# A change to a kernel

A Trainium2 kernel in raw Bass. Each change is traced through the code before it is run; then its result is given, and at the end why.

## The inputs

The reference program's inputs, by name, type and shape:

~~~text
x: float32 [4, 1024, 256]
ctx_1024: float32 [4, 77, 256]
L0_ffn_gate_w: float32 [16, 256]
L0_ffn_gate_b: float32 [16]
L0_ffn_We1: float32 [16, 256, 128]
L0_ffn_be1: float32 [16, 128]
L0_ffn_We2: float32 [16, 128, 256]
L0_ffn_be2: float32 [16, 256]
L0_ffn_We3: float32 [16, 256, 128]
L0_ffn_be3: float32 [16, 128]
L0_ffn_ws1: float32 [256, 256]
L0_ffn_bs1: float32 [256]
L0_ffn_ws2: float32 [256, 256]
L0_ffn_bs2: float32 [256]
L0_ffn_ws3: float32 [256, 256]
L0_ffn_bs3: float32 [256]
~~~

## The kernel

This version passes the check below. Parts that the changes do not touch are left out, as marked.

~~~python
import concourse.bass as bass
from concourse import mybir
ALU = mybir.AluOpType
ACT = mybir.ActivationFunctionType
AX = mybir.AxisListType
# ... lines 6 to 11 stand in the diff
CTX = 77
KC = D // P
CH = S // QUAD
# ... lines 15 to 17 left out
NT = (CTX + LANES - 1) // 2
# ... lines 19 to 21 left out
BACK = 64
PICK = 7
KR = BACK + NT
RUN = CH * (CTX + 1)
SEG = CH * (NT + LANES)
TILES = B * S // P
TOK = B * S
E = 16
G = 4
I = 128
MS = 2
# ... lines 33 to 39 stand in the diff
PW = 3 * B * XW // PICK
DUMP = 2 * TOK
# ... lines 42 to 45 left out
GT = 8
LAG = 2
# ... lines 48 to 50 left out
def build(nc, x, ctx, gate_w, gate_b, we1, be1, we2, be2, we3, be3, ws1, bs1, ws2, bs2, ws3, bs3, out):
# ... lines 52 to 54 left out
        return nc.alloc_psum_tensor(name, shape, dt)
    def sem(name):
# ... lines 57 to 67 stand in the diff
    def place(name, shape, dt=F32, at=None):
        cursor = top if at is None else at
        off = cursor[0]
        cursor[0] = off + size(shape, dt)
        assert cursor[0] <= nc.sbuf_usable_end, (name, cursor[0])
        return nc.alloc_sbuf_tensor_at(name, shape, dt, offset=off)
    ident = place("ident", [P, P])
# ... lines 75 to 77 left out
    sm = place("sm", [P, 10, CH])
# ... lines 79 to 87 left out
    xk = place("xk", [P, TILES, XW])
    w13_at = top[0]
    w13 = place("w13", [P, KC, E, WD])
    w2_at = top[0]
    w2 = place("w2", [P, E, WD])
    cost = place("cost", [P, CTX, CH], at=[w2_at])
    sw1 = place("sw1", [P, KC, MS * I])
    sw3 = place("sw3", [P, KC, MS * I])
    sw2 = place("sw2", [P, MS, D])
    sb1 = place("sb1", [P, MS])
# ... lines 98 to 104 stand in the diff
    ids = place("ids", [P, TILES])
    slot = place("slot", [P, 2, TILES], I32)
    wt = place("wt", [P, 2, TILES])
    etab = place("etab", [P, SLOT_TILES], I32)
    first_row = place("first_row", [P, E])
    lanes = place("lanes", [P, 8])
    landed = place("landed", [P, 8], I32)
    fill_row = place("fill_row", [P, E], I32)
    idx = place("idx", [P, 8], I32)
# ... lines 114 to 117 left out
    ctx_mean = place("ctx_mean", [CTX, B])
    low = top[0]
# ... lines 120 to 126 stand in the diff
    split_row = (split_at - r_at) // (4 * W)
    M = place("M", [P, NT, W])
    cst = place("cst", [P, NT, W])
    f_at = top[0]
    F = place("F", [P, NT, W])
    v_at = top[0]
    V = place("V", [P, NT + 1, W], BF16)
    A = place("A", [P, NT + 1, W], BF16)
    raw_at = top[0]
    raw = place("raw", [P, 2, NT, CH])
    xT = place("xT", [P, 2, KC, 4, P])
# ... lines 138 to 146 stand in the diff
    pick = place("pick", [CTX, KR], BF16, at=[pick_at])
    assert pick_at + size([CTX, KR], BF16) <= raw_at
    inv = place("inv", [P, CTX, CH], at=[f_at])
    rest = place("rest", [P, CTX, CH], at=[m_at])
    cursor = [low]
# ... lines 152 to 174 left out
    gw = place("gw", [E, D], at=[m_at + 8192])
    mask = place("mask", [P, 2, NT, CH], BF16, at=[r_at])
    maskU = place("maskU", [P, KR, CH], BF16, at=[raw_at])
    maskT = place("maskT", [KR, TILES, P], BF16, at=[m_at])
    cursor = [low]
# ... lines 180 to 182 left out
    score, t1, t2, t3 = (place(n, [P, GT, E], at=cursor) for n in ("score", "t1", "t2", "t3"))
    gs, gk, gp = (place(n, [P, GT, G], at=cursor) for n in ("gs", "gk", "gp"))
# ... lines 185 to 211 stand in the diff
    silu_at = cursor[0]
    silu = place("silu", [P, 2, MS, 512], at=cursor)
    assert cursor[0] <= front_end, (cursor[0], front_end)
# ... lines 215 to 222 stand in the diff
    back = [place(f"back{g}", [P, 4, 2, D], at=cursor) for g in range(2)]
    assert cursor[0] <= prev_at
    back += [place("back2", [P, 4, 2, D], at=[low]), place("back3", [P, 4, 2, D], at=[r_at])]
    assert low + size([P, 4, 2, D], F32) <= r_at
    cursor = [w13_at]
    back += [place(f"back{g}", [P, 4, 2, D], at=cursor) for g in range(4, 8)]
    psT = [[ps(f"psT{h}{c}", [P, 4, P]) for c in range(KC)] for h in range(2)]
    psD = [ps(f"psD{h}", [P, 4, P]) for h in range(2)]
    psC = [ps(f"psC{i}", [P, 512]) for i in range(2)]
    psA = [psC[c][:, 0:B * CTX] for c in range(KC)]
    psM = psD[1][:, :, :].rearrange("p a b -> p (a b)")[:, 0:B * CTX]
    psS = psC[0][:, 384:384 + CTX]
    psG = psC[0][:, 464:464 + E]
    psW = psD[0][:, 0, 0:KC * E].rearrange("p (c e) -> p c e", c=KC)
    psQ = psC[1][0:CTX, 0:B * E].rearrange("i (b e) -> i b e", b=B)
    psL = psD[0][:, :, :].rearrange("p a b -> p (a b)").rearrange("p (t e) -> p t e", e=E)
# ... lines 239 to 245 stand in the diff
    def ys(u):
        return (ys_near, ys_far)[u % 8 // 4][:, u % 4, :]
    spare = psD[0][:, :, :].rearrange("p a b -> p (a b)")
# ... lines 249 to 258 left out
    def live(i, c):
        return not isinstance(i, int) or 0 <= 8 * i + c < SLOT_TILES
    def head(i, c):
        return isinstance(i, int) and 8 * i + c < 0
# ... lines 263 to 329 left out
    biases_loaded = sem("biases_loaded")
    expert_weights_loaded = sem("expert_weights_loaded")
    filled = sem("filled")
    fill_ready = sem("fill_ready")
# ... lines 334 to 347 left out
    ids_staged = sem("ids_staged")
# ... lines 349 to 364 left out
    x_gated = sem("x_gated")
# ... lines 366 to 378 stand in the diff
    silu_done = sem("silu_done")
# ... lines 380 to 385 left out
    etab_ready = sem("etab_ready")
    shared_small = sem("shared_small")
    tail_in = [sem(f"tail_in{i}") for i in range(8)]
# ... lines 389 to 394 stand in the diff
    passed = sem("passed")
# ... lines 396 to 400 left out
    def ends_out(b, lo, hi):
        at = PAD + b * (QUAD * RUN - PAD) + CH * lo
        dst = bass.AP(tensor=cost_skew.tensor, offset=at, ap=[[RUN, QUAD], [HALF + 2 * PAD * b, 2], [1, (hi - lo) * CH]])
# ... lines 404 to 427 left out
        return bass.AP(tensor=t, offset=lo * CH, ap=[[CTX * CH, P], [(CTX - hi - lo) * CH, 2], [1, (hi - lo) * CH]])
    with nc.Block() as block:
        @block.sync
        def _(sp):
            sp.dma_start(ctx_sb[:, :, :], ctx.rearrange("b i d -> i b d")).then_inc(ctx_loaded, 16)
            for g in range(4):
                sp.dma_start(xk[:, 8 * g:8 * g + 8, 0:D], x_rows[:, 8 * g:8 * g + 8, :]).then_inc(x_loaded[g], 16)
# ... lines 435 to 468 left out
            sp.dma_start(gb[:, :], gate_b.partition_broadcast(P)).then_inc(shared_small, 16)
# ... lines 470 to 476 stand in the diff
                sp.dma_start(mask_skew[:, :, lo:hi, :].rearrange("p s t k -> p s (t k)"),
                             mask[:, :, lo:hi, :].rearrange("p s t k -> p s (t k)")).then_inc(mask_out, 16)
                for rows in MASK_READS:
                    if rows[0] == lo:
                        sp.wait_ge(mask_out, 16 * (part + 1))
                        for h in range(2 if lo else 1):
                            for b in range(B):
                                sp.dma_start(*mask_rows(b, h, *rows)).then_inc(mask_in, 16)
            sp_row = [sp.alloc_register(f"sp_row{u}") for u in range(8)]
            sp.wait_ge(fill_rows_ready, 1)
# ... lines 487 to 502 stand in the diff
            sp.wait_ge(spare_filled, 16 * SPARE_TILES)
            sp.wait_ge(filled, 16 * E)
            sp.wait_ge(scattered[0], 32 * (GT - LAG) * (TILES // GT))
            sp.wait_ge(scattered[1], 32 * LAG * (TILES // GT))
            for u in range(8):
                load_slots(0, u)
            with sp.Fori(1, SLOT_TILES // 8) as i:
                for u in range(8):
                    load_later(i, u)
            for u in range(SLOT_TILES % 8):
# ... lines 513 to 520 left out
            sp.wait_ge(h_ready, 2 * EARLY)
            for g in range(4):
                load_results(g)
            sp.wait_ge(y_done, SLOT_TILES)
            for g in range(4, 8):
                load_results(g)
            for g in range(7):
                sp.wait_ge(combined, g + 1)
                sp.dma_start(out_rows[:, 4 * g:4 * g + 4, :], xk[:, 4 * g:4 * g + 4, 0:D]).then_inc(out_done, 16)
            for j in range(2):
                sp.wait_ge(z_used, 2 * 7 + j + 1)
                sp.dma_start(out_rows[:, 28 + 2 * j:30 + 2 * j, :], xk[:, 28 + 2 * j:30 + 2 * j, 0:D]).then_inc(out_done, 16)
            for u in range(8):
                sp.wait_ge(res_out[u], 16 * len(range(u, SLOT_TILES, 8)))
            sp.wait_ge(out_done, 16 * 9)
        @block.gpsimd
        def _(pool):
            pool.memset(zeros[:, :], 0.0).then_inc(zeros_ready, 1)
            pool.memset(ident[:, :], 0.0).then_inc(pool_step, 1)
            pool.memset(ones[:, :], 1.0)
            pool.memset(eps[:, :], EPS)
            pool.memset(tiny[:, :], 1e-30).then_inc(fill_ready, 1)
            pool.memset(mean_w[:, :], 1.0 / D).then_inc(const_ready, 1)
            pool.wait_ge(pool_step, 1)
            pool.affine_select(out=ident[:, :], in_=ident[:, :], compare_op=ALU.not_equal, fill=1.0, base=0,
                               pattern=[[-1, P]], channel_multiplier=1).then_inc(const_ready, 1)
# ... lines 547 to 551 left out
            pool.affine_select(out=before[:, :], in_=before[:, :], compare_op=ALU.is_gt, fill=0.0, base=0,
                               pattern=[[1, P]], channel_multiplier=-1).then_inc(const_ready, 1)
            pool.affine_select(out=low_e[:, :, :], in_=low_e[:, :, :], compare_op=ALU.is_gt, fill=0.0, base=0,
                               pattern=[[1, G], [-1, G]], channel_multiplier=0).then_inc(const_ready, 1)
# ... lines 556 to 559 left out
            pool.iota(first_row[:, :], [[RG, E]], base=0, channel_multiplier=0,
                      allow_small_or_imprecise_dtypes=True).then_inc(const_ready, 1)
            for n, (lo, each) in enumerate(((0, TOK // (P // 2)), (P // 2, P // (P // 2)))):
                pool.wait_ge(const_ready, 7 + n)
                pool.iota(base_e[lo:lo + P // 2, :], [[each, E]], base=0, channel_multiplier=0,
                          allow_small_or_imprecise_dtypes=True).then_inc(const_ready, 1)
            pool.wait_ge(const_ready, 9)
            pool.iota(ids[:, :], [[2, TILES]], base=0, channel_multiplier=2 * TILES,
# ... lines 568 to 575 stand in the diff
            pool.tensor_copy(ctx_rest[:, :, :], ctx_sb[:, :, :])
            pool.tensor_copy(ctx_split[:, 0, :, 0:D], ctx_sb[:, :, :]).then_inc(split_step, 1)
# ... lines 578 to 588 left out
            for lo, hi, base, step in ((0, BACK, 0, -1), (BACK, KR, 1 - CTX, 1)):
                pool.affine_select(out=pick[:, lo:hi], in_=pick[:, lo:hi], compare_op=ALU.not_equal, fill=1.0, base=base,
                                   pattern=[[step, hi - lo]], channel_multiplier=1).then_inc(pick_ready, 1)
# ... lines 592 to 607 left out
            pool.iota(tile_no[:, :], [[1, SLOT_TILES]], base=0, channel_multiplier=0,
                      allow_small_or_imprecise_dtypes=True).then_inc(tables_ready, 1)
# ... lines 610 to 615 stand in the diff
            h_by = {9: 1, 28: 4, 42: 6, 47: 7, 48: 8, 54: 9, 56: 10, 62: 11}
            z_by = {19: 1, 34: 3, 35: 4, 50: 5, 51: 6, 58: 7, 60: 8}
# ... lines 618 to 624 stand in the diff
                        pool.wait_ge(gathered, gathered_by[k])
                    if k in turned_by:
# ... lines 627 to 629 left out
                    if k in h_by:
                        pool.wait_ge(h_ready, h_by[k])
# ... lines 632 to 639 stand in the diff
                    ins = pool.tensor_scalar(diag[:, w, u, :], ident[:, :], wt[:, w, TILES - 4 + u:TILES - 3 + u], None,
                                             ALU.mult)
            ins.then_inc(diag_ready, 1)
            def send(i, u):
                pool.wait_ge(y_read, 8 * i + u + 1)
                if not isinstance(i, int) or 8 * i + u + 4 <= SLOT_TILES:
                    pool.wait_ge(h_done, 8 * i + u + 4)
                pool.sem_inc(passed, 1)
                pool.indirect_dma_start(
                    out=results, out_offset=bass.IndirectOffsetOnAxis(ap=idx[:, u:u + 1], axis=0),
# ... lines 650 to 657 left out
        def _(act):
# ... lines 659 to 661 left out
            for c in range(KC):
                act.activation(ctxT[:, c, :, :].rearrange("p b i -> p (b i)"), psA[c], ACT.Copy,
                               scale=2.0).then_inc(ctxT_ready, 1)
# ... lines 665 to 674 left out
            def inverse_std(h):
                s = slice(CH // 2 * h, CH // 2 * (h + 1))
                act.wait_ge(var_ready, h + 1)
                act.activation(sm[:, 3, s], sm[:, 2, s], ACT.Ln).then_inc(log_ready, 1)
                act.wait_ge(log_ready, h + 1)
                act.activation(sm[:, 1, s], sm[:, 3, s], ACT.Exp, scale=-0.5).then_inc(std_ready, 1)
            def scaled(n):
                act.wait_ge(dist_ready, n + 1)
                act.wait_ge(norm_ready, n // 4 + 1)
                for k in range(4 * n, 4 * n + 4):
                    ins = act.activation(cost[:, :, k], psD[n % 2][:, k % 4, 0:CTX], ACT.Identity,
                                         scale=sm[:, 1, k:k + 1], bias=sm[:, 9, k:k + 1])
# ... lines 687 to 689 left out
            act.activation(gwT[:, :, :], psW, ACT.Copy).then_inc(gate_ready, 1)
            copy_turned(1)
            act.wait_ge(aa_spread, 1)
            act.activation(aa_row[:, :], psS, ACT.Copy).then_inc(row_ready, 1)
# ... lines 694 to 701 left out
            for part in range(len(PARTS)):
# ... lines 703 to 707 left out
                act.activation(r, c, ACT.Ln, bias=tiny[:, :]).then_inc(logged, 1)
                act.wait_ge(logged, part + 1)
                act.activation(r, r, ACT.Exp, scale=-0.5).then_inc(inverted, 1)
            def skewed(part):
                lo, hi = PARTS[part]
                act.wait_ge(cost_in[part], 32)
                act.activation(cst[:, lo:hi, 1:W].rearrange("p t (s k) -> p t s k", s=2),
                               raw[:, :, lo:hi, :].rearrange("p s t k -> p t s k"), ACT.Copy).then_inc(cst_ready, 1)
# ... lines 716 to 722 left out
            def mean_rows(lo, hi):
                for T in range(lo, hi):
                    if T >= 2:
                        act.wait_ge(x_mean_step, T - 1)
                    act.activation(psC[0][:, T % 2 * D:T % 2 * D + D], xk[:, T, 0:D], ACT.Copy, scale=-1.0 / D,
                                   accum_out=xk[:, T, XM:XW]).then_inc(x_mean_step, 1)
# ... lines 729 to 736 left out
            act.activation(ctx_sb[:, :, 0:E], psQ, ACT.Copy, scale=-0.5).then_inc(ctx_gate_read, 1)
# ... lines 738 to 742 left out
            for n in range(PICK):
                act.wait_ge(ctx_picked, n + 1)
                act.activation(ctx_parts[:, :, :, :].rearrange("r s b d -> r (s b d)")[:, PW * n:PW * n + PW],
                               psC[n % 2][0:KR, 0:PW], ACT.Copy).then_inc(picks_copied, 1)
# ... lines 747 to 751 left out
            act.activation(xk[:, :, D:XM], psL, ACT.Copy).then_inc(x_gate_ready, 1)
# ... lines 753 to 755 left out
            act.activation(minus[:, :], ident[:, :], ACT.Copy, scale=-1.0).then_inc(minus_ready, 1)
            act.activation(bs2_rows[0:1, :], bs2b[0:1, :], ACT.Copy)
            act.activation(bs2_part[:, 0, :], bs2b[:, :], ACT.Copy).then_inc(bs2_step, 1)
            act.wait_ge(bs2_left, 1)
            act.activation(bs2_rows[QUAD:QUAD + 1, :], psB[QUAD:QUAD + 1, :], ACT.Copy)
            act.activation(bs2_part[:, 1, :], psB, ACT.Copy).then_inc(bs2_step, 1)
            act.wait_ge(bs2_left, 2)
            act.activation(bs2_rows[2 * QUAD:2 * QUAD + 1, :], psB[2 * QUAD:2 * QUAD + 1, :],
                           ACT.Copy).then_inc(bs2_split, 1)
# ... lines 765 to 767 left out
            def mask_turns(g):
                act.wait_ge(mask_turned, g + 1)
                act.activation(maskT[:, GT * g + 4:GT * g + 8, :].rearrange("i t p -> i (t p)"),
# ... lines 771 to 777 stand in the diff
                act.activation(x2T[:, n // 2, :, lo:lo + 2 * P],
# ... lines 779 to 786 stand in the diff
            def shared_silu_half(g, m):
                act.wait_ge(h_ready, 2 * g + m + 1)
                if g >= 2:
                    act.wait_ge(z_ready, 2 * (g if g == 6 else g - 1))
                act.activation(silu[:, silu_half(g), m, :], psT[m][0][:, :, :].rearrange("p a b -> p (a b)"), ACT.Silu,
                               bias=sb1[:, m:m + 1]).then_inc(silu_ready, 1)
            def squares(*Ts):
                for T in Ts:
# ... lines 795 to 799 left out
                    act.activation(square[:, T % 2, :], xk[:, T, 0:D], ACT.Square, bias=xk[:, T, XM:XW],
                                   accum_out=sm[:, 2, T:T + 1]).then_inc(squared2, 1)
# ... lines 802 to 805 left out
            for g in range(TILES // GT):
# ... lines 807 to 809 left out
                act.activation(sm[:, 3, s], sm[:, 2, s], ACT.Ln, scale=1.0 / D, bias=eps[:, :]).then_inc(log2_ready, 1)
                act.wait_ge(log2_ready, g + 1)
                act.activation(sm[:, 1, s], sm[:, 3, s], ACT.Exp, scale=-0.5).then_inc(std2_ready, 1)
                squares(n, n + 1)
                exponentials(g)
                for pair in range(GT // 2):
# ... lines 816 to 824 stand in the diff
                else:
# ... lines 826 to 836 left out
            def act_step_of(i, c):
                q = 8 * i + c
                if live(i, c + 2):
# ... lines 840 to 842 left out
                    if not head(i, c - 2):
# ... lines 844 to 852 stand in the diff
                    if not head(i, c - 2):
                        act.wait_ge(gated, q - 1)
                    act.activation(sg[:, c % 2, :], psH[c % 4][:, 0:P], ACT.Silu,
                                   bias=w13f[:, bass.ds(e + D, 1)]).then_inc(silu_done, 1)
            act.wait_ge(etab_ready, 1)
            act.wait_ge(expert_weights_loaded, 112)
            pipeline(act, act_step_of)
            def scale_rows(g, *ws):
                act.wait_ge(tail_in[g], 16)
                for w in ws:
                    for T in range(4 * g, 4 * g + 4):
                        ins = act.activation(back[g][:, T % 4, w, :], back[g][:, T % 4, w, :], ACT.Copy,
                                             scale=wt[:, w, T:T + 1])
# ... lines 866 to 871 left out
            for u in range(4, 8):
                act.wait_ge(res_out[u], 16 * len(range(u, SLOT_TILES, 8)))
# ... lines 874 to 879 left out
        def _(pe):
            pe.wait_ge(const_ready, 2)
            pe.wait_ge(ctx_loaded, 16)
            for c in range(KC):
                for b in range(B):
                    mm = pe.transpose(psC[c][:, b * CTX:(b + 1) * CTX], ctx_sb[:, b, c * P:(c + 1) * P],
                                      ident[0:CTX, 0:CTX])
            mm.then_inc(ctx_turned, 1)
            pe.wait_ge(weights_loaded, 16)
            for c in range(KC):
                mm = pe.transpose(psW[:, c, :], gw[:, c * P:(c + 1) * P], ident[0:E, 0:E])
            mm.then_inc(gate_turned, 1)
            def centre():
                pe.wait_ge(ctxT_ready, KC)
                for c in range(KC):
                    mm = pe.matmul(psM, mean_w[:, :], ctxT[:, c, :, :].rearrange("p b i -> p (b i)"),
                                   start=(c == 0), stop=(c == KC - 1))
                mm.then_inc(mean_spread, 1)
                pe.wait_ge(squares_ready, KC)
                for b in range(B):
                    for c in range(KC):
                        mm = pe.matmul(psS[QUAD * b:QUAD * b + QUAD, :], ones[:, :], ctx_sq[:, c, b, :],
                                       start=(c == 0), stop=(c == KC - 1))
                mm.then_inc(aa_spread, 1)
# ... lines 904 to 907 left out
            def turn(n):
# ... lines 909 to 912 left out
                for c in range(KC):
                    for k in range(4):
                        mm = pe.transpose(psT[h][c][:, k, :], xk[:, 4 * n + k, c * P:(c + 1) * P], ident[:, :])
                mm.then_inc(turned, 1)
            def distances(n):
# ... lines 918 to 924 left out
                for k in range(4):
                    for b in range(B):
                        for c in range(KC):
                            mm = pe.matmul(psD[h][QUAD * b:QUAD * b + QUAD, k, 0:CTX],
                                           xT[:, h, c, k, QUAD * b:QUAD * b + QUAD], ctxT[:, c, b, :],
                                           start=(c == 0), stop=(c == KC - 1))
                mm.then_inc(dist_ready, 1)
# ... lines 932 to 939 left out
            for c in range(KC):
                mm = pe.matmul(psG, mean_w[:, :], gwT[:, c, :], start=(c == 0), stop=(c == KC - 1))
            mm.then_inc(gate_mean, 1)
            pe.wait_ge(gate_centred, 1)
            for b in range(B):
                for c in range(KC):
                    mm = pe.matmul(psQ[:, b, :], ctxT[:, c, b, :], gwT[:, c, :], start=(c == 0), stop=(c == KC - 1))
            mm.then_inc(ctx_gated, 1)
            def turn_nat(n):
                if n >= 2:
                    pe.wait_ge(nat_copied, n - 1)
                for c in range(KC):
                    for k in range(4):
                        mm = pe.transpose(psT[n % 2][c][:, k, :], xk[:, 4 * n + k, c * P:(c + 1) * P], ident[:, :])
                mm.then_inc(nat_turned, 1)
            def gate(n):
                pe.wait_ge(nat_copied, n + 1)
                for k in range(4):
                    for c in range(KC):
                        mm = pe.matmul(psL[:, 4 * n + k, :], xT[:, n % 2, c, k, :], gwT[:, c, :],
                                       start=(c == 0), stop=(c == KC - 1))
                mm.then_inc(x_gated, 1)
# ... lines 962 to 995 left out
            def turn_mask(T):
                dst = turned_bank(T // GT, T % GT // 4)[:, T % 4 * P:(T % 4 + 1) * P]
                pe.transpose(dst[0:BACK, :], maskU[:, 0:BACK, T], identb[:, :])
                mm = pe.transpose(dst[BACK:KR, :], maskU[:, BACK:KR, CH - 1 - T], identb[:, :])
                if T % GT == GT - 1:
                    mm.then_inc(mask_turned, 1)
            for T in range(2 * GT):
                turn_mask(T)
            def gather(T):
# ... lines 1005 to 1014 left out
                for part in range(3):
                    for b in range(B):
                        mm = pe.matmul(bank[QUAD * b:QUAD * b + QUAD, :], maskT[:, T, QUAD * b:QUAD * b + QUAD],
# ... lines 1018 to 1029 stand in the diff
                out_ = psR[:, GT * g:GT * g + GT, :]
                pe.matmul(out_, before[:, :], ohb[:, GT * g:GT * g + GT, :], start=True, stop=False)
                pe.matmul(out_, onesb[:, :], base_e[:, :].unsqueeze(1).to_broadcast([P, GT, E]), start=False, stop=False)
                if g:
                    pe.matmul(out_, onesb[:, :], prevb[:, g, :].unsqueeze(1).to_broadcast([P, GT, E]),
                              start=False, stop=False)
                for t in range(GT - 1):
                    later = GT - 1 - t
                    mm = pe.matmul(psR[:, GT * g + t + 1:GT * g + GT, :], onesb[:, :],
                                   ohb[:, GT * g + t, :].unsqueeze(1).to_broadcast([P, later, E]),
                                   start=False, stop=(t == GT - 2))
                mm.then_inc(ranked, 1)
            def shared_h_part(g, m, w):
# ... lines 1043 to 1051 left out
                for c in range(KC):
                    mm = pe.matmul(psT[m][w][:, :, :].rearrange("p a b -> p (a b)"),
                                   (sw1, sw3)[w][:, c, m * P:(m + 1) * P], x2T[:, g, c, :],
                                   start=(c == 0), stop=(c == KC - 1))
                if w:
                    mm.then_inc(h_ready, 1)
# ... lines 1058 to 1060 left out
            def shared_z_tile(g, j, u):
# ... lines 1062 to 1071 left out
                for m in range(MS):
                    mm = pe.matmul(z, silu[:, silu_half(g), m, (2 * j + u) * P:(2 * j + u + 1) * P], sw2[:, m, :],
                                   start=False, stop=(g < 7 and m == MS - 1))
                if g == 7:
# ... lines 1076 to 1078 left out
                    for w in range(2):
                        mm = pe.matmul(z, diag[:, w, 2 * j + u, :], back[7][:, 2 * j + u, w, :],
                                       start=False, stop=(w == 1))
                if u:
                    mm.then_inc(z_ready, 1)
# ... lines 1084 to 1131 left out
            pe.matmul(psN, onesb[:, :], prevb[:, TILES // GT, :], start=True, stop=True).then_inc(counted, 1)
            pe.wait_ge(x2T_ready, TILES // 2)
            warm_up(4, psD[0])
            for g in range(TILES // GT - 1, EARLY + AHEAD):
                shared_h(g, 0)
                shared_h(g, 1)
                shared_z(g - 1)
# ... lines 1139 to 1154 stand in the diff
                        pe.wait_ge(gated, q - 3)
# ... lines 1156 to 1162 stand in the diff
                if live(i, c - 2):
                    e = expert(pe, pe_expert, c - 2)
                    pe.wait_ge(gated, q - 1)
                    if not head(i, c - 4):
                        pe.wait_ge(y_read, q - 3)
                    pe.matmul(psY[c % 2], hgT[:, (c - 2) % 4, :], w2f[:, bass.ds(e, D)],
                              start=True, stop=True).then_inc(y_done, 1)
            pe.wait_ge(etab_ready, 1)
# ... lines 1171 to 1175 left out
            pe.wait_ge(y_read, SLOT_TILES)
# ... lines 1177 to 1182 left out
        def _(dve):
# ... lines 1184 to 1193 left out
            def variance(s, ready):
# ... lines 1195 to 1200 left out
                dve.tensor_scalar(sm[:, 2, s], sm[:, 6, s], 1.0 / D, EPS, ALU.mult, ALU.add).then_inc(ready, 1)
# ... lines 1202 to 1214 left out
            def norms(h):
# ... lines 1216 to 1220 left out
                dve.tensor_tensor(sm[:, 9, s], sm[:, 6, s], t, ALU.mult).then_inc(norm_ready, 1)
# ... lines 1222 to 1229 left out
            dve.tensor_copy(identb[:, :], ident[:, :]).then_inc(parts_ready, 1)
# ... lines 1231 to 1404 left out
            def take(*Ts):
                for T in Ts:
# ... lines 1407 to 1409 left out
                    dve.tensor_tensor(xk[:, T, :], gather_bank(T), xk[:, T, :], ALU.add).then_inc(x2_ready, 1)
# ... lines 1411 to 1419 left out
            def shared_add(g):
                for j in range(2):
                    n = 2 * g + j
                    dve.wait_ge(z_ready, n + 1)
                    pair = xk[:, 2 * n:2 * n + 2, 0:D]
# ... lines 1425 to 1483 left out
            def weigh(g):
                s = slice(GT * g, GT * g + GT)
                link(dve.tensor_tensor(prod_w[:, :, :, :], orig[:, s, :].unsqueeze(1).to_broadcast([P, 2, GT, E]),
                                       oh[:, :, s, :], ALU.mult))
                return dve.tensor_reduce(wt[:, :, s], prod_w[:, :, :, :], AX.X, ALU.add)
            def place_rows(g):
# ... lines 1490 to 1492 left out
                link(dve.tensor_tensor(prod_s[:, :, :, :], psR[:, s, :].unsqueeze(1).to_broadcast(two), oh[:, :, s, :],
                                       ALU.mult))
# ... lines 1495 to 1501 stand in the diff
            dve.wait_ge(x_gate_ready, 1)
# ... lines 1503 to 1506 left out
            for g in range(TILES // GT):
# ... lines 1508 to 1516 left out
                dve.tensor_tensor(sm[:, 4, s], xk[:, s, XM], sm[:, 1, s], ALU.mult).then_inc(norm2_ready, 1)
# ... lines 1518 to 1548 left out
            dve.tensor_scalar(jump[:, :], te[:, :], -float(P), float(RG), ALU.mult, ALU.add)
            link(dve.tensor_tensor_scan(tend[:, :], one_e[:, :], te[:, :], 0.0, ALU.mult, ALU.add))
# ... lines 1551 to 1556 stand in the diff
            shared_act_half(TILES // GT - 1, 0)
            link(dve.tensor_reduce(tmp[:, 0:SLOT_TILES], passed_e[:, :, :], AX.X, ALU.add))
            shared_act_half(TILES // GT - 1, 1)
            dve.tensor_scalar(etab[:, :], tmp[:, 0:SLOT_TILES], float(E - 1), float(WD), ALU.min, ALU.mult)
# ... lines 1561 to 1567 stand in the diff
            for g in range(TILES // GT, EARLY + AHEAD):
                shared_act_half(g, 0)
# ... lines 1570 to 1572 left out
            def dve_step_of(i, c):
                q = 8 * i + c
                if live(i, c - 3):
# ... lines 1576 to 1580 left out
                    dve.tensor_tensor(ys(r), psY[r % 2], b2f[:, bass.ds(e, D)],
                                      ALU.add).then_inc(y_read, 1)
                if live(i, c + 2):
# ... lines 1584 to 1586 left out
                    if not head(i, c - 2):
                        dve.wait_ge(h_done, q - 1)
# ... lines 1589 to 1599 stand in the diff
                        dve.wait_ge(y_done, q - 3)
# ... lines 1601 to 1607 stand in the diff
            parts_of = (0, 2, 4, 6, 8, 9, 10)
            def combine(g, w):
                rows = xk[:, 4 * g:4 * g + 4, 0:D]
                if g in whole or (g and w):
                    dve.wait_ge(scaled_rows, parts_of[g] - 1 + w)
                    ins = dve.tensor_tensor(rows, back[g][:, :, w, :], rows, ALU.add)
# ... lines 1614 to 1623 left out
            def shared_add_half(g, j):
                n = 2 * g + j
                dve.wait_ge(z_ready, n + 1)
                pair = xk[:, 2 * n:2 * n + 2, 0:D]
# ... lines 1628 to 1670 left out
~~~

## The check

Each version is built for the chip and then run in the instruction-level simulator with its race detector on. The run must end, and the outputs must be finite and agree with the reference within bounds. A version can fail by a data race, a semaphore race, a deadlock, NaN or inf, wrong values, a read of memory that it has not written, or a refusal by the build. The simulator fills memory that was never written with NaN and refuses most reads of bytes that still belong to an earlier tile.

## Change 1, to the kernel above

~~~diff
--- before.py
+++ after.py
@@ -6,6 +6,7 @@
 F32 = mybir.dt.float32
 BF16 = mybir.dt.bfloat16
 I32 = mybir.dt.int32
+U16 = mybir.dt.uint16
 P = 128
 QUAD = 32
 B, S, D = 4, 1024, 256
@@ -33,7 +34,8 @@
 SLOT_TILES = (2 * TOK + E * (P - 1)) // P
 SPARE_TILES = 16
 RG = TOK + P
-ROW = D + 2
+HALF_ROW = D + 16
+ROW = HALF_ROW
 WD = D + 2
 XW = D + E + 1
 XM = D + E
@@ -57,11 +59,12 @@
         return nc.alloc_semaphore(name)
     cost_skew = nc.dram_tensor("cost_skew", (2 * P * RUN + 4 * LANES * CH,), F32, kind="Internal").ap()
     mask_skew = nc.dram_tensor("mask_skew", (P, 2, NT + LANES, CH), BF16, kind="Internal").ap()
-    slot_rows = nc.dram_tensor("slot_rows", (E * RG + SPARE_TILES * P, ROW), F32, kind="Internal").ap()
+    slot_rows = nc.dram_tensor("slot_rows", (2 * (E * RG + SPARE_TILES * P), HALF_ROW), U16, kind="Internal").ap()
     results = nc.dram_tensor("results", (DUMP, D), F32, kind="Internal").ap()
+    slot_pairs = slot_rows.rearrange("(s h) q -> s (h q)", h=2)
     top = [(nc.sbuf_base + 63) // 64 * 64]
     def size(shape, dt):
-        n = 2 if dt is BF16 else 4
+        n = 2 if dt in (BF16, U16) else 4
         for k in shape[1:]:
             n *= k
         return (n + 31) // 32 * 32
@@ -98,7 +101,7 @@
     sb3 = place("sb3", [P, MS])
     gwT = place("gwT", [P, KC, E])
     gb = place("gb", [P, E])
-    fill = place("fill", [P, ROW])
+    fill = place("fill", [P, 2 * HALF_ROW], U16)
     before = place("before", [P, P], BF16)
     onesb = place("onesb", [P, P], BF16)
     base_e = place("base_e", [P, E], BF16)
@@ -120,7 +123,7 @@
     ends = place("ends", [P, 2, NT, CH])
     r_at = top[0]
     R = place("R", [P, NT + 1, W])
-    top[0] = r_at + 13504
+    top[0] = r_at + 12224
     m_at = top[0]
     split_at = m_at - size([CTX, 3, B, XW], BF16)
     ctx_split = place("ctx_split", [CTX, 3, B, XW], BF16, at=[split_at])
@@ -138,9 +141,9 @@
     ctx_sb = place("ctx_sb", [CTX, B, D])
     ctx_rest = place("ctx_rest", [CTX, B, D])
     ctxT = place("ctxT", [P, KC, B, CTX])
-    top[0] = max(top[0], m_at + 82336)
+    aa_row = place("aa_row", [P, CTX])
+    top[0] = max(top[0], m_at + 83968)
     front_end = top[0]
-    aa_row = place("aa_row", [P, CTX])
     ctx_parts = place("ctx_parts", [KR, 3, B, XW], BF16)
     root = place("root", [P, CTX, CH], at=[v_at])
     pick_at = v_at + size([P, CTX, CH], F32)
@@ -185,27 +188,30 @@
     r1, r2 = (place(n, [P, GT], at=cursor) for n in ("r1", "r2"))
     slotf = place("slotf", [P, 2, GT], at=cursor)
     te, tend, one_e, jump = (place(n, [P, E], at=cursor) for n in ("te", "tend", "one_e", "jump"))
+    tile_no = place("tile_no", [P, SLOT_TILES], at=cursor)
+    tile_row = place("tile_row", [P, SLOT_TILES], at=cursor)
+    rowtab = place("rowtab", [P, SLOT_TILES], I32, at=cursor)
+    rowf = place("rowf", [P, SLOT_TILES], at=cursor)
+    prevb = place("prevb", [P, TILES // GT + 1, E], BF16, at=cursor)
     assert cursor[0] <= r_at
     jumps = place("jumps", [P, SLOT_TILES, E], at=[low])
     cursor = [r_at]
     prod_s, prod_w = (place(n, [P, 2, GT, E], at=cursor) for n in ("prod_s", "prod_w"))
+    norm_at = cursor[0]
     passed_e = place("passed_e", [P, SLOT_TILES, E], at=cursor)
+    norm = place("norm", [P, 4, D], at=[norm_at])
     tmp = place("tmp", [P, 512], at=cursor)
     square = tmp[:, :].rearrange("p (two d) -> p two d", two=2)
-    tile_no = place("tile_no", [P, SLOT_TILES], at=cursor)
-    tile_row = place("tile_row", [P, SLOT_TILES], at=cursor)
     sg = place("sg", [P, 2, P], at=cursor)
     hgT = place("hgT", [P, 4, P], at=cursor)
-    rowtab = place("rowtab", [P, SLOT_TILES], I32, at=cursor)
-    rowf = place("rowf", [P, SLOT_TILES], at=cursor)
     assert cursor[0] <= m_at
     w_now = place("w_now", [P, 4, KC, 2 * I], at=[m_at])
     assert size([P, 4, KC, 2 * I], F32) <= size([KR, TILES, P], BF16)
     cursor = [m_at + size([KR, TILES, P], BF16)]
     stage_at = cursor[0]
-    stage = place("stage", [P, TILES, ROW], at=cursor)
+    stage = place("stage", [P, TILES, 2, HALF_ROW], U16, at=cursor)
+    stage_ids = stage[:, :, 0, D:D + 4].bitcast(F32)
     prev_at = cursor[0]
-    prevb = place("prevb", [P, TILES // GT + 1, E], BF16, at=cursor)
     x2T_at = cursor[0]
     x2T = place("x2T", [P, TOK // 512, KC, 512], at=cursor)
     diag = place("diag", [P, 2, 4, P], at=[x2T_at + 4 * size([P, KC, 512], F32)])
@@ -215,8 +221,8 @@
     ys_far = place("ys_far", [P, 4, D], at=[silu_at])
     b2 = place("b2", [P, E, WD], at=[prev_at])
     cursor = [stage_at]
-    xs = place("xs", [P, 8, ROW], at=cursor)
-    xsT = place("xsT", [P, 4, KC, P], at=cursor)
+    xsT = place("xsT", [P, 8, KC, P], at=cursor)
+    slot_ids = place("slot_ids", [P, 8, 2], at=cursor)
     ys_near = place("ys_near", [P, 4, D], at=cursor)
     assert cursor[0] <= prev_at
     cursor = [cursor[0]]
@@ -239,7 +245,6 @@
     psR = psD[1][:, :, :].rearrange("p a b -> p (a b)").rearrange("p (t e) -> p t e", e=E)
     psN = psC[0][:, 0:E]
     psB = psC[1][:, 0:D]
-    psX = [psD[h][:, 0:2, :].rearrange("p a b -> p (a b)") for h in range(2)]
     psH = [psT[0][h][:, 0:2, :].rearrange("p a b -> p (a b)") for h in range(2)] + [psC[h][:, 0:2 * P] for h in range(2)]
     psY = [psT[1][h][:, 0:2, :].rearrange("p a b -> p (a b)") for h in range(2)]
     psZ = [[psT[1][j][:, :, :].rearrange("p a b -> p (a b)") for j in range(2)], [psC[j][:, :] for j in range(2)]]
@@ -366,13 +371,13 @@
     x_gate_ready = sem("x_gate_ready")
     spare_filled = sem("spare_filled")
     staged = sem("staged")
+    normed = sem("normed")
+    row_pads = sem("row_pads")
     h_ready = sem("h_ready")
     silu_ready = sem("silu_ready")
     act_ready = sem("act_ready")
     z_ready = sem("z_ready")
     z_used = sem("z_used")
-    x_turned = sem("x_turned")
-    xT_copied = sem("xT_copied")
     h_done = sem("h_done")
     w_act = sem("w_act")
     w_dve = sem("w_dve")
@@ -389,6 +394,7 @@
     scattered = [sem(f"scattered{late}") for late in range(2)]
     split_step = sem("split_step")
     xs_loaded = [sem(f"xs_loaded{i}") for i in range(8)]
+    ids_loaded = [sem(f"ids_loaded{i}") for i in range(8)]
     res_out = [sem(f"res_out{i}") for i in range(8)]
     zeros_ready = sem("zeros_ready")
     bs2_loaded = sem("bs2_loaded")
@@ -470,7 +476,7 @@
             sp.dma_start(bs2b[:, :], bs2.partition_broadcast(P)).then_inc(bs2_loaded, 16)
             sp.wait_ge(fill_ready, 3)
             for n in range(SPARE_TILES):
-                sp.dma_start(slot_rows[E * RG + n * P:E * RG + (n + 1) * P, :], fill[:, :]).then_inc(spare_filled, 16)
+                sp.dma_start(slot_pairs[E * RG + n * P:E * RG + (n + 1) * P, :], fill[:, :]).then_inc(spare_filled, 16)
             for part, lo in enumerate(MASK_CUTS):
                 hi = NT if part == 0 else MASK_CUTS[part - 1]
                 sp.wait_ge(mask_ready, part + 1)
@@ -487,16 +493,21 @@
             for e in range(E):
                 sp.reg_load(sp_row[e % 4], fill_row[0:1, e:e + 1])
                 at = sp.snap(sp_row[e % 4], min_val=e * RG, max_val=e * RG + TOK)
-                sp.dma_start(slot_rows[bass.ds(at, P), :], fill[:, :]).then_inc(filled, 16)
+                sp.dma_start(slot_pairs[bass.ds(at, P), :], fill[:, :]).then_inc(filled, 16)
             sp.wait_ge(h_ready, 2 * 4)
-            sp.dma_start(b2[:, :, 0:D], be2.partition_broadcast(P)).then_inc(biases_loaded, 16)
+            sp.dma_start(b2[:, 0:E - 1, 0:D], be2[0:E - 1, :].partition_broadcast(P)).then_inc(biases_loaded, 16)
+            sp.wait_ge(h_ready, 2 * 5)
+            sp.dma_start(b2[:, E - 1:E, 0:D], be2[E - 1:E, :].partition_broadcast(P)).then_inc(biases_loaded, 16)
             def load_slots(i, u):
                 if u % 4 == 0:
                     load_four(sp, sp_row, rowtab, i, u)
-                at = sp.snap(sp_row[u % 8], min_val=0, max_val=E * RG + (SPARE_TILES - 1) * P)
-                sp.dma_start(xs[:, u, :], slot_rows[bass.ds(at, P), :]).then_inc(xs_loaded[u], 16)
+                at = sp.snap(sp_row[u % 8], min_val=0, max_val=2 * (E * RG + (SPARE_TILES - 1) * P))
+                rows = slot_rows[bass.ds(at, 2 * P), :]
+                sp.dma_start_transpose(xsT[:, u, :, :].bitcast(U16), rows[:, 0:D]).then_inc(xs_loaded[u], 16)
+                sp.dma_start(slot_ids[:, u, :].bitcast(U16), rows.rearrange("(s h) q -> s h q", h=2)[:, 0, D:D + 4]
+                             ).then_inc(ids_loaded[u], 16)
             def load_later(i, u):
-                sp.wait_ge(x_turned, 8 * i + u - 7)
+                sp.wait_ge(h_done, 8 * i + u - 7)
                 sp.wait_ge(id_copied, 8 * i + u - 7)
                 load_slots(i, u)
             sp.wait_ge(etab_ready, 1)
@@ -568,8 +579,9 @@
                       allow_small_or_imprecise_dtypes=True).then_inc(const_ready, 1)
             pool.iota(ramp[:, :], [[1, QUAD]], base=0, channel_multiplier=0,
                       allow_small_or_imprecise_dtypes=True).then_inc(ramp_ready, 1)
-            pool.memset(fill[:, 0:D], 0.0).then_inc(fill_ready, 1)
-            pool.iota(fill[:, D:ROW], [[1, 2]], base=DUMP, channel_multiplier=1,
+            pool.memset(fill[:, :].bitcast(F32), 0.0).then_inc(fill_ready, 1)
+            pool.wait_ge(fill_ready, 2)
+            pool.iota(fill[:, D:D + 4].bitcast(F32), [[1, 2]], base=DUMP, channel_multiplier=1,
                       allow_small_or_imprecise_dtypes=True).then_inc(fill_ready, 1)
             pool.memset(pick[:, :], 0.0).then_inc(pick_ready, 1)
             pool.wait_ge(ctx_loaded, 16)
@@ -610,6 +622,9 @@
             pool.wait_ge(tables_ready, 1)
             pool.iota(tile_row[:, :], [[P, SLOT_TILES]], base=0, channel_multiplier=1,
                       allow_small_or_imprecise_dtypes=True).then_inc(tables_ready, 1)
+            pool.memset(stage[:, :, 0, D + 4:HALF_ROW], 0).then_inc(row_pads, 1)
+            pool.memset(stage[:, :, 1, D:HALF_ROW], 0).then_inc(row_pads, 1)
+            pool.wait_ge(row_pads, 2)
             gathered_by = {1: 15, 2: 17, 3: 18, 5: 20, 14: 23, 16: 25, 17: 26, 21: 28, 30: 30, 31: 31, 32: 32}
             turned_by = {6: 5, 8: 6, 10: 7, 12: 8, 22: 9, 23: 10, 25: 11, 27: 12, 36: 13, 38: 14, 39: 15, 41: 16}
             ranked_by = {13: 2, 29: 3, 43: 4}
@@ -618,7 +633,7 @@
             for T in range(TILES):
                 if T % GT == 0:
                     pool.wait_ge(routed, T // GT + 1)
-                    pool.wait_ge(staged, T + GT)
+                    pool.wait_ge(staged, (T + GT) // 2)
                 for w in range(2):
                     k = 2 * T + w
                     if k in gathered_by:
@@ -632,8 +647,8 @@
                     if k in z_by:
                         pool.wait_ge(z_ready, z_by[k])
                     pool.indirect_dma_start(
-                        out=slot_rows, out_offset=bass.IndirectOffsetOnAxis(ap=slot[:, w, T:T + 1], axis=0),
-                        in_=stage[:, T, :], in_offset=None).then_inc(scattered[T % GT // (GT - LAG)], 16)
+                        out=slot_pairs, out_offset=bass.IndirectOffsetOnAxis(ap=slot[:, w, T:T + 1], axis=0),
+                        in_=stage[:, T, :, :].rearrange("p h q -> p (h q)"), in_offset=None).then_inc(scattered[T % GT // (GT - LAG)], 16)
             pool.wait_ge(etab_ready, 1)
             for w in range(2):
                 for u in range(4):
@@ -771,7 +786,7 @@
                                turned_bank(g, 1), ACT.Copy).then_inc(maskT_act, 1)
             mask_turns(0)
             act.wait_ge(const_ready, CONSTS)
-            act.activation(stage[:, :, D:D + 1], ids[:, :].unsqueeze(2), ACT.Copy).then_inc(ids_staged, 1)
+            act.activation(stage_ids[:, :, 0:1], ids[:, :].unsqueeze(2), ACT.Copy).then_inc(ids_staged, 1)
             def turned2(n):
                 act.wait_ge(x2_turned, n + 1)
                 lo = n % 2 * 2 * P
@@ -779,8 +794,16 @@
                                psD[0][:, :, :].rearrange("p (c u) t -> p c (u t)", c=KC),
                                ACT.Copy).then_inc(x2T_ready, 1)
             def stage_tile(T):
-                act.activation(stage[:, T, 0:D], xk[:, T, 0:D], ACT.Identity, scale=sm[:, 1, T:T + 1],
-                               bias=sm[:, 4, T:T + 1]).then_inc(staged, 1)
+                if T % 2 == 0 and T >= 4:
+                    act.wait_ge(staged, T // 2 - 1)
+                act.activation(norm[:, T % 4, :], xk[:, T, 0:D], ACT.Identity, scale=sm[:, 1, T:T + 1],
+                               bias=sm[:, 4, T:T + 1]).then_inc(normed, 1)
+            def stage_halves(n):
+                act.wait_ge(normed, 2 * n + 2)
+                at = n % 2 * 2
+                act.activation(stage[:, 2 * n:2 * n + 2, :, 0:D],
+                               norm[:, at:at + 2, :].bitcast(U16).rearrange("p t (d h) -> p t h d", h=2),
+                               ACT.Copy).then_inc(staged, 1)
             def exponentials(g):
                 act.wait_ge(shifted, g + 1)
                 act.activation(orig[:, GT * g:GT * g + GT, :], t1[:, :, :], ACT.Exp).then_inc(expd, 1)
@@ -816,9 +839,11 @@
                     stage_tile(GT * g + 2 * pair)
                     if pair:
                         turned2(GT // 2 * g + pair - 1)
+                        stage_halves(GT // 2 * g + pair - 1)
                     stage_tile(GT * g + 2 * pair + 1)
                     if pair == 1:
                         squares(n + 2)
+                stage_halves(GT // 2 * g + GT // 2 - 1)
                 turned2(GT // 2 * g + GT // 2 - 1)
                 if g == 0:
                     mask_turns(2)
@@ -844,9 +869,6 @@
                         act.wait_ge(h_done, q - 1)
                     act.activation(w_now[:, (c + 2) % 4, 1, :], w13f[:, bass.ds(E * WD + e, 2 * I)],
                                    ACT.Copy).then_inc(w_act, 1)
-                    act.wait_ge(x_turned, q + 3)
-                    act.activation(xsT[:, (c + 2) % 4, :, :].rearrange("p c t -> p (c t)"),
-                                   psX[c % 2], ACT.Copy).then_inc(xT_copied, 1)
                 if live(i, c):
                     e = expert(act, act_expert, c)
                     act.wait_ge(h_done, q + 1)
@@ -1018,12 +1040,12 @@
                                        ctx_parts[:, part, b, :], start=(part == 0), stop=(part == 2))
                 mm.then_inc(gathered, 1)
             def turn2(n):
-                pe.wait_ge(staged, 2 * n + 2)
+                pe.wait_ge(normed, 2 * n + 2)
                 if n:
                     pe.wait_ge(x2T_ready, n)
                 for u in range(2):
                     for c in range(KC):
-                        mm = pe.transpose(psD[0][:, 2 * c + u, :], stage[:, 2 * n + u, c * P:(c + 1) * P], ident[:, :])
+                        mm = pe.transpose(psD[0][:, 2 * c + u, :], norm[:, (2 * n + u) % 4, c * P:(c + 1) * P], ident[:, :])
                 mm.then_inc(x2_turned, 1)
             def ranks(g):
                 pe.wait_ge(oh_ready, g + 1)
@@ -1139,16 +1161,8 @@
             pe_expert = [pe.alloc_register(f"pe_expert{u}") for u in range(8)]
             def pe_step_of(i, c):
                 q = 8 * i + c
-                if live(i, c + 2):
-                    r = c + 2
-                    pe.wait_ge(xs_loaded[r % 8], 16 * (i + r // 8 + 1))
-                    if not head(i, c):
-                        pe.wait_ge(xT_copied, q + 1)
-                    for k in range(KC):
-                        mm = pe.transpose(psX[r % 2][:, k * P:(k + 1) * P], xs[:, r % 8, k * P:(k + 1) * P], ident[:, :])
-                    mm.then_inc(x_turned, 1)
                 if live(i, c):
-                    pe.wait_ge(xT_copied, q + 1)
+                    pe.wait_ge(xs_loaded[c % 8], 16 * (i + c // 8 + 1))
                     pe.wait_ge(w_act, q + 1)
                     pe.wait_ge(w_dve, q + 1)
                     if not head(i, c - 4):
@@ -1156,7 +1170,7 @@
                     for lo in (0, I):
                         for k in range(KC):
                             mm = pe.matmul(psH[c % 4][:, lo:lo + P], w_now[:, c % 4, k, lo:lo + I],
-                                           xsT[:, c % 4, k, :], start=(k == 0), stop=(k == KC - 1))
+                                           xsT[:, c % 8, k, :], start=(k == 0), stop=(k == KC - 1))
                     mm.then_inc(h_done, 1)
                 if live(i, c + 1) and (c + 1) % 4 == 0:
                     load_four(pe, pe_expert, etab, i, c + 1)
@@ -1495,7 +1509,7 @@
                 link(dve.tensor_reduce(slotf[:, :, :], prod_s[:, :, :, :], AX.X, ALU.add))
                 if g == 0:
                     dve.wait_ge(ids_staged, 1)
-                dve.tensor_copy(stage[:, s, D + 1:ROW], slotf[:, 0, :].unsqueeze(2))
+                dve.tensor_copy(stage_ids[:, s, 1:2], slotf[:, 0, :].unsqueeze(2))
                 dve.tensor_copy(slot[:, :, s], slotf[:, :, :]).then_inc(routed, 1)
             dve.wait_ge(shared_small, 96)
             dve.wait_ge(const_ready, CONSTS)
@@ -1551,6 +1565,7 @@
             link(weigh(TILES // GT - 1))
             sq = [P, SLOT_TILES, E]
             dve.wait_ge(tables_ready, 2)
+            dve.wait_ge(staged, TILES // 2)
             link(dve.tensor_tensor(passed_e[:, :, :], tend[:, :].unsqueeze(1).to_broadcast(sq),
                                    tile_no[:, :].unsqueeze(2).to_broadcast(sq), ALU.is_le))
             start(dve.tensor_tensor(jumps[:, :, :], passed_e[:, :, :], jump[:, :].unsqueeze(1).to_broadcast(sq), ALU.mult))
@@ -1561,7 +1576,7 @@
             shared_add(TILES // GT - 2)
             link(dve.tensor_reduce(rowf[:, :], jumps[:, :, :], AX.X, ALU.add))
             link(dve.tensor_tensor(rowf[:, :], rowf[:, :], tile_row[:, :], ALU.add))
-            dve.tensor_copy(rowtab[:, :], rowf[:, :]).then_inc(etab_ready, 1)
+            dve.tensor_scalar(rowtab[:, :], rowf[:, :], 2.0, None, ALU.mult).then_inc(etab_ready, 1)
             link(dve.tensor_scalar(te[:, 0:8], lanes[:, :], tend[:, E - 1:E], -3.5, ALU.add, ALU.add))
             link(dve.tensor_scalar(te[:, 0:8], te[:, 0:8], 0.125, ROUND, ALU.mult, ALU.add))
             dve.tensor_scalar(landed[:, :], te[:, 0:8], -ROUND, 16.0, ALU.add, ALU.mult).then_inc(landed_ready, 1)
@@ -1589,11 +1604,11 @@
                     dve.tensor_copy(w_now[:, (c + 2) % 4, 0, :], w13f[:, bass.ds(e, 2 * I)]).then_inc(w_dve, 1)
                 if live(i, c):
                     e = expert(dve, dve_expert, c)
-                    dve.wait_ge(xs_loaded[c % 8], 16 * (i + c // 8 + 1))
+                    dve.wait_ge(ids_loaded[c % 8], 16 * (i + c // 8 + 1))
                     if not head(i, c - 8):
                         dve.wait_ge(res_out[c % 8], 16 * (i + c // 8))
-                    dve.scalar_tensor_tensor(out=idx[:, c % 8:c % 8 + 1], in0=xs[:, c % 8, D + 1:ROW],
-                                             scalar=rowf[:, bass.ds(q, 1)], in1=xs[:, c % 8, D:D + 1],
+                    dve.scalar_tensor_tensor(out=idx[:, c % 8:c % 8 + 1], in0=slot_ids[:, c % 8, 1:2],
+                                             scalar=rowf[:, bass.ds(q, 1)], in1=slot_ids[:, c % 8, 0:1],
                                              op0=ALU.not_equal, op1=ALU.add).then_inc(id_copied, 1)
                     dve.wait_ge(silu_done, q + 1)
                     if not head(i, c - 4):
@@ -1601,7 +1616,7 @@
                     dve.scalar_tensor_tensor(out=hgT[:, c % 4, :], in0=psH[c % 4][:, P:2 * P],
                                              scalar=w13f[:, bass.ds(e + D + 1, 1)], in1=sg[:, c % 2, :],
                                              op0=ALU.add, op1=ALU.mult).then_inc(gated, 1)
-            dve.wait_ge(biases_loaded, 16)
+            dve.wait_ge(biases_loaded, 32)
             dve.wait_ge(expert_weights_loaded, 112)
             pipeline(dve, dve_step_of)
             whole = (1, 2, 3, 4)
~~~

### Trace

1. Diff, hunk by hunk.
- U16 and HALF_ROW=272; `slot_rows` becomes U16 half-rows with the view `slot_pairs`; `fill` becomes U16.
- R's span shrinks to 12224; `aa_row` moves before `front_end`; the floor becomes m_at+83968.
- `tile_no`, `tile_row`, `rowtab`, `rowf`, `prevb` move to the low region; `norm` shares with `passed_e`.
- `stage` becomes [P,32,2,272] U16 with the `stage_ids` view; `prevb` leaves the place before `x2T`.
- `xs` is dropped; `xsT` gets 8 slots and `slot_ids` is added; `psX`, `x_turned`, `xT_copied` go.
- New semaphores: normed, row_pads, ids_loaded.
- SP: the `b2` load is split in two, and `load_slots` uses a DMA transpose. Pool: fill, pads, scatter. Act: norm, then halves. PE: no slot turns. DVE: ids, doubled `rowtab`, a new staged wait.

2. Constants. W=65, from `cst[:, lo:hi, 1:W]` split as 2 by CH=32. D=256, WD=258, TILES=32, E=16, SLOT_TILES=79. R is (NT+1)*260 bytes. The unseen LANES matters only for NT; 16 gives NT=46 and R=12220, rounded to 12224, which fits the new constant.

3. Space after r_at. `prod_s` and `prod_w` take 2048, `passed_e` 5056, `tmp` 2048, `sg` 1024, `hgT` 2048: 12224, equal to m_at. `norm` is 4096, inside `passed_e`. From m_at: `maskT` 8192; `stage` 32*2*272*2=34816, ending at 43008; `x2T` 32768, ending at 75776; `silu` 8192, ending at 83968. That equals `front_end`, so the assert holds. In the stage area, 8192+64+4096+16384=28736 is below 34816. `ctx_parts` moves from r_at+96160 to r_at+96192, a growth of 32 bytes. These close.

4. Halves. Does U16 survive ACT? Integers below 65536 are exact in fp32 internal compute. `norm[...].bitcast(U16)` split `(d h)` puts low halves at h=0 and high halves at h=1. After the transpose, column 2s+h rebuilds float s in `xsT[:, u, c, s]`. The row pitch is 544 bytes, a multiple of 32, the element is 2 bytes, 256 rows are a multiple of 16, the destination is SBUF, and SP issues it. The Trainium skill's DMA page allows a plain transpose there. All transposes come from SP, so there is one stream. Row numbers double through `rowtab` times 2.0, at most below 139264, exact in fp32.

5. `norm` ring. `stage_tile(4)` rewrites norm[0]. ACT has passed `turned2(0)`, which waits x2_turned>=1, in pair 1, and `act.wait_ge(staged, 1)` covers its own halves read. A middle trip, T=16 in g=2: `turned2(6)` ran in pair 3 of g=1, and staged>=7 is waited. T=30 waits staged>=14 after `turned2(13)`. The ring closes. `passed_e` then waits staged>=16; PE's read in `turn2(15)` is not covered by that wait, and whether `counted` covers it depends on PE order in left-out lines.

6. Fill and pads. `fill_ready` is 1 from tiny, 2 from the memset, and the iota waits for 2 and raises 3; SP waits 3. Halves, ids (bytes 512 to 519) and two pad memsets cover all 272 columns of both half rows before scatter; pool waits `row_pads` 2, `staged` at (T+8)//2=4, 8, 12, 16, and `routed`. Whether early pads meet front-phase data rests on left-out pool waits.

7. Pipeline waits. `load_later` for tile 8i+u needs tile 8i+u-8 read: `h_done` 8i+u-7 is exactly its count, and `id_copied` likewise. PE waits `xs_loaded[c % 8]` before the matmul, DVE waits `ids_loaded`. First trip i=0, c=0: 16. Later i=0, c=8: 32. These close. No user of `x_turned` or `xT_copied` remains in the printed lines.

8. `b2`. Why is expert 15 loaded later? `b2 = place("b2", [P, E, WD], at=[prev_at])` spans 16*258*4=16512 bytes. Now `prev_at = cursor[0]` and `x2T_at = cursor[0]` are the same address, since `prevb` (160 bytes) left. x2T slots 0 to 3 cover 16384 bytes, so b2's last 128 bytes fall in slot 4. Experts 0 to 14 end below 15480; expert 15 starts there and its 256 columns end at 16504. The wait `h_ready, 2 * 5` lets slot 4 be consumed first, so x2T itself closes.

9. What else starts at slot 4? `diag = place("diag", [P, 2, 4, P], at=[x2T_at + 4 * size([P, KC, 512], F32)])` starts at prev_at+16384. Before the change it started at prev_at+160+16384=16544, clear of b2's end at 16512. Now `b2[:, 15, 226:256]`, bytes 16384 to 16504, is the same memory as `diag[:, 0, 0, 0:30]`.

10. Are the two writes ordered? SP issues the expert-15 DMA after h_ready>=10 and its landing raises only `biases_loaded`. Pool does `pool.wait_ge(etab_ready, 1)`, then `pool.tensor_scalar(diag[:, w, u, :], ...)`. The loop lines between them hold no wait on `biases_loaded`. `etab_ready` comes from DVE, whose printed wait `dve.wait_ge(biases_loaded, 32)` follows the etab work. h_ready, which pool also waited for, precedes the DMA's issue and says nothing of its landing. So no printed edge joins DMA write and pool write.

11. Could lifetimes be disjoint instead? DVE reads `b2f[:, bass.ds(e, D)]` throughout the expert pipeline; the last expert reads columns 226 to 255. PE reads `diag[:, w, 2 * j + u, :]` for g==7 with `back[7]`, which is loaded after y_done reaches SLOT_TILES. Both contents are wanted across the pipeline, so even a lucky order destroys one: either the bias tail becomes diag values, or the diagonal's first 30 columns become biases. A second conflict is likely pool's diag write beside DVE's b2 reads, since DVE waits for no `diag_ready`.

12. Weighing. The layout conflict of `diag` and expert 15 of `b2` follows from printed sizes and does not depend on LANES. The race detector meets the unordered SP DMA write and Pool write before outputs are compared; wrong values would follow otherwise. The `passed_e` question is second and uncertain, and the builder's acceptance of the three-dimensional transpose destination is the smaller build risk. Forecast: a data race on those bytes.

Verdict before the run: it fails with a data race (chance of passing: 6 in 100).

### Result

The version failed with a data race.

~~~text
RaceCondition: Single-core race (core 0)
WRITE(diag_170) without proper synchronization with prior op WRITE(b2_173) that updates biases_loaded to 32, but this WRITE only waited on biases_loaded >= 0. The prior op is SDMA packets on HWDGE queue of SP (qSPDynamicHW) engines 0,1,2,3,4,5,6,7,8,9,10,11,12,13,14,15 (#87 on engine 0).
Prior Instruction I-408 :  SP DMACopy wait:S[h_ready]>=10 out=[dt.float32@b2_173_set+3870:[[4128, 128], [1, 256]]] in=[dt.float32@in_L0_ffn_be2_set+3840:[[0, 128], [1, 256]]] queue=qSPDynamicHW mode=Copy oob_is_err=True cce_op=AluOpType.bypass single_packet=False ant_dge_precooked=True  update:S[biases_loaded]+=16
Current Instruction I-1191 :  PL TensorScalarPtr wait:S[etab_ready]>=1 out=[dt.float32@diag_170_set:[[1024, 128], [1, 128]]] in=[dt.float32@ident_49_set:[[128, 128], [1, 128]], dt.float32@wt_80_set+28:[[64, 128], [1, 1]]] op0=AluOpType.mult reverse0=False op1=AluOpType.bypass reverse1=False apply_transpose=False is_tensor_scalar_addr=False is_scalar_tensor_tensor=False is_tensor_tensor_scan=False negate_second_output=False 
~~~

## Trying a fix

Steps 8 to 11 found this fault. I-408 is the expert-15 load, starting at element 3870 of `b2` (15*258), and I-1191 is Pool's first `diag` write. The shared bytes are 16384 to 16504 after `prev_at`. DVE and PE need both contents, so `diag` needs other bytes: slot 5 of `x2T`, once consumed.

~~~diff
--- before.py
+++ after.py
@@ -215,5 +215,5 @@
     x2T_at = cursor[0]
     x2T = place("x2T", [P, TOK // 512, KC, 512], at=cursor)
-    diag = place("diag", [P, 2, 4, P], at=[x2T_at + 4 * size([P, KC, 512], F32)])
+    diag = place("diag", [P, 2, 4, P], at=[x2T_at + 5 * size([P, KC, 512], F32)])
     silu_at = cursor[0]
     silu = place("silu", [P, 2, MS, 512], at=cursor)
@@ -651,4 +651,5 @@
                         in_=stage[:, T, :, :].rearrange("p h q -> p (h q)"), in_offset=None).then_inc(scattered[T % GT // (GT - LAG)], 16)
             pool.wait_ge(etab_ready, 1)
+            pool.wait_ge(h_ready, 2 * 6)
             for w in range(2):
                 for u in range(4):
~~~

`diag` now spans bytes 20480 to 24576 after `x2T_at`, clear of `b2`, which ends at 16512, and of `silu` at 32768. Pool last waited for `h_ready` 11, so the wait for 12 covers PE's final read of slot 5. PE issues both halves of group 5 together, and neither half is seen to need `diag`, so a deadlock is unlikely. A later fault in the transposed loads, the doubled rows or the id reads may still have been hidden by this race. Chance of passing: 72 in 100.

The patched version passed the check.

The run confirms that the reported race is gone and that no other failure shows in the simulator; the patched version was not run on a chip. The patch cures the overlap, but Pool's `diag` writes now wait for group 5. That PE reaches group 5 there rests on `EARLY + AHEAD`, whose values are not printed: a guess the run bore out. The stage area's tail above `back1` could hold `diag` too, behind waits on both `scattered` semaphores.

## Why change 1 failed

The rule comes from the message: two writes to the same bytes by a DMA and an engine need waits that order them, and here both contents are wanted at once where the code writes them, so a wait between the two writes alone would still lose one. Before the change the 160 bytes of `prevb` kept `diag` clear of the table. A chip would be harmed too: `diag` and expert 15 of `b2` share bytes and both contents are wanted, so either order of the two writes destroys one (not run).

The trace in hindsight. The forecast was right. Steps 8 to 10 decided it.

Step 11's second conflict, `diag` against DVE's `b2` reads, is gone in the patched version because the two no longer overlap.

Step 2's LANES of 16 was a guess, and its "matters only for NT" is wrong: LANES also enters `SEG`, `cost_skew` and `mask_skew`, none of which the change resizes. Step 5's `passed_e` question and step 6's pad question rested on left-out lines. The passing run settles those for the simulator only, and it settles the transpose's build.

To carry over. When a buffer is taken out of a hand-laid overlay, recompute the start of every buffer placed relative to the address that slid, and compare each with the ends of buffers that reuse the same base; a wait added for one neighbour does not cover another.
